# A change to a kernel

A Trainium2 kernel in raw Bass. Each change is traced through the code before it is run; then its result is given, and at the end why.

## The inputs

From the reference program:

~~~python
kernel_name = 'mk_cond_resid_d2_seqx_r2_c152d2'
~~~

The reference program's inputs, by name, type and shape:

~~~text
x: float32 [4, 1024, 1024]
fside_BxSx1_0: float32 [4, 1024, 1]
cond_2048: float32 [4, 1024]
L1_cond_W_emb: float32 [1024, 2048]
L1_cond_b_emb: float32 [2048]
L1_cond_g_norm: float32 [1024]
L1_cond_W_qkv: float32 [1024, 3072]
L1_cond_g_q: float32 [64]
L1_cond_g_k: float32 [64]
L1_cond_W_out: float32 [1024, 1024]
~~~

## The kernel

This version passes the check below. Parts that the changes do not touch are left out, as marked.

~~~python
from contextlib import ExitStack
import concourse.bass as bass
from concourse import mybir
F32 = mybir.dt.float32
F32R = mybir.dt.float32r
BF16 = mybir.dt.bfloat16
I32 = mybir.dt.int32
U8 = mybir.dt.uint8
ALU = mybir.AluOpType
ACT = mybir.ActivationFunctionType
AX = mybir.AxisListType.X
P = 128
LOWEST = -3.4028234663852886e38
SIGN = -2147483648
def wait(e, sem, value):
    if not isinstance(value, int) or value > 0:
        e.wait_ge(sem, value)
def wait_apart(e, sem, value, passed):
    e.wait_ge(sem, value)
    if not isinstance(value, int):
        e.sem_inc(passed, 1)
def cond_block(nc, x, s_in, cond, w_emb, b_emb, g_norm, w_qkv, g_q, g_k, w_out, out, ctx):
    B, N, D = x.shape
    T = N // P
    KT = D // P
    DH = g_q.shape[0]
    HEADS = D // DH
    PAIRS = HEADS // 2
# ... lines 29 to 32 left out
    EPS = 1e-6
    HALF = N // 2
# ... lines 35 to 37 left out
    def sem(name):
        return ctx.enter_context(nc.semaphore(name))
    def sb(name, shape, dt=F32):
        return ctx.enter_context(nc.sbuf_tensor(name, shape, dt))
# ... lines 42 to 44 left out
    sq = sb("sq", [P, 4, DH])
    qkn = sb("qkn", [P, 2, 6, DH])
# ... lines 47 to 58 left out
    small = {n: sb(n, [P, w]) for n, w in dict(
        ss=8, rs=8, half4=4, rl=T, kmx=T, knm=T, kz=T, krz=T, kw=T, cnt=8, tot4=4, tot=1, neq=1, reach=1,
        pre=1, r0=1, rank=1, carry=1, ssx=T, rsx=T).items()}
    ss, rs, half4, rl = (small[n] for n in ("ss", "rs", "half4", "rl"))
# ... lines 63 to 78 left out
    vh = inner.enter_context(nc.sbuf_tensor("vh", [P, 2, T, 2, DH + 1], F32R))
    vl = inner.enter_context(nc.sbuf_tensor("vl", [P, 2, T, 2, DH + 1], F32R))
# ... lines 81 to 88 left out
    inner.enter_context(nc.sbuf_tensor("below_wf", [P, N], F32))
    wf = inner.enter_context(nc.sbuf_tensor("wf", [P, KT, 3, P], F32))
    vhf = inner.enter_context(nc.sbuf_tensor("vhf", [P, 2, T, 2, DH + 1], F32))
    inner.enter_context(nc.sbuf_tensor("below_wo", [P, 2 * T * 2 * (DH + 1)], F32))
# ... lines 93 to 97 left out
    inner.enter_context(nc.sbuf_tensor("below_xtmp", [P, N], F32))
# ... lines 99 to 102 left out
    inner.enter_context(nc.sbuf_tensor("below_xlo", [P, KT * N + 3 * N], F32))
    xlo = inner.enter_context(nc.sbuf_tensor("xlo", [P, 6, HALF], F32R))
    inner.enter_context(nc.sbuf_tensor("below_xlo2", [P, 2 * N], F32))
# ... lines 106 to 118 left out
        return x67[:, t - 6, :] if t >= 6 else xin[side(b)][:, t % 2, :]
    def low_at(k):
        return xlo[:, k, :] if k < 6 else xlo2[:, k - 6, :]
    def full_at(k):
        return xtmp[:, k, :] if k < 6 else pf[:, 2, (k - 6) * HALF:(k - 5) * HALF]
    def tri(b):
        return scn[side(b)][:, 3 * P:4 * P]
    params = spare[0:NC + 24, 0:P]
    gqk = spare[:, 2 * P:3 * P].rearrange("p (a d) -> p a d", a=2)
    w_full, w_high, w_low = (a[:].rearrange("p k s c -> p (k s c)") for a in (wf, wh, wl))
    tb = otok[:].rearrange("p t c -> p (t c)")
    mask = xr[1][:].rearrange("p a n -> p (a n)").bitcast(BF16)
    ones = stage[:].rearrange("p a n -> p (a n)").bitcast(BF16)[:, 0:HALF]
    mask_cuts = [0, 3072, 5632, 7168, T * N]
    cond_rows = pf[0:B, 0:2, :]
    xres, yout = pf[:, 0, :], pf[:, 1, :]
    pst = ctx.enter_context(nc.psum_tensor("pst", [P, 4, HALF], F32))
    ppv = ctx.enter_context(nc.psum_tensor("ppv", [P, 2, HALF], F32))
    pax = ctx.enter_context(nc.psum_tensor("pax", [P, 2, HALF], F32))
    paxr = pax[:].bitcast(F32R)
    d_par, d_wemb, d_gqk, d_s, d_tb, d_w, d_wo = (
        sem(n) for n in ("d_par", "d_wemb", "d_gqk", "d_s", "d_tb", "d_w", "d_wo"))
    d_key = [sem(f"d_key{t}") for t in range(T)]
    d_xin = [sem(f"d_xin{t}") for t in range(2)]
    d_x67 = [sem(f"d_x67{t}") for t in range(2)]
    d_x1 = [sem(f"d_x1{t}") for t in range(2)]
    d_res = [sem(f"d_res{t}") for t in range(2)]
    d_y = [sem(f"d_y{t}") for t in range(2)]
    c_pool, c_cst, c_par, c_parT, c_cnd, c_rows, c_cndT = (
        sem(n) for n in ("c_pool", "c_cst", "c_par", "c_parT", "c_cnd", "c_rows", "c_cndT"))
    k_max, k_key, k_exp, k_diag = sem("k_max"), sem("k_key"), sem("k_exp"), sem("k_diag")
    passed = sem("passed")
    y_mask, y_sum, y_up = sem("y_mask"), sem("y_sum"), sem("y_up")
    z_init, z_cnt, z_sum, z_tot, z_up = (sem(n) for n in ("z_init", "z_cnt", "z_sum", "z_tot", "z_up"))
    f_dve, f_tri, f_x1, f_sq, f_rs, f_xr, f_xt, f_ev = (
        sem(n) for n in ("f_dve", "f_tri", "f_x1", "f_sq", "f_rs", "f_xr", "f_xt", "f_ev"))
# ... lines 155 to 160 stand in the diff
    o_wi, o_mm, o_add = sem("o_wi"), sem("o_mm"), sem("o_add")
    d_ost, d_oe = sem("d_ost"), sem("d_oe")
    d_oin = [sem(f"d_oin{t}") for t in range(2)]
    w_h, w_l, f_lo, c_one, a_vs = (sem(n) for n in ("w_h", "w_l", "f_lo", "c_one", "a_vs"))
    d_wst, d_w2, d_wos, c_tri = sem("d_wst"), sem("d_w2"), sem("d_wos"), sem("c_tri")
    d_xst = sem("d_xst")
    d_xl = [sem(f"d_xl{r}") for r in range(2)]
    oT_scr = nc.dram_tensor("oT_scr", [D, N], F32, kind="Internal").ap()
    xl_scr = nc.dram_tensor("xl_scr", [T, P, KT * P], F32, kind="Internal").ap()
    xl_parts = xl_scr.rearrange("t p (k c) -> p t k c", k=KT)
    w_scr = nc.dram_tensor("w_scr", [PAIRS, P, 2, KT * 3 * P], F32, kind="Internal").ap()
    wo_scr = nc.dram_tensor("wo_scr", [P, KT, N], F32, kind="Internal").ap()
    oT_pairs = oT_scr.rearrange("(i p) n -> p i n", p=P)
    x_v = x.rearrange("b (p t) n -> b p t n", t=T)
    out_v = out.rearrange("b (p t) n -> b p t n", t=T)
    wqkv_v = w_qkv.rearrange("(k p) (s i c) -> p k s i c", p=P, s=3, i=PAIRS)
    def qkv_bank(alone, t):
        return ppv[:, 0, :] if alone and t % 2 else pax[:, 0, :]
    def row_banks(hh, alone=False):
        return pst[:, 2:4, :] if hh else pax if alone else pst[:, 0:2, :]
    def evicted(hh):
        return heads_t if hh else ostg
    def max_banks(alone, j):
        return ppv if alone and (j + j // T) % 2 else pax
    early = xhf[:, 0:KT - 1, HALF:N]
    def late(b, t):
        at = heads_t[:] if t % 2 else vhf[:, b % 2].rearrange("p t h d -> p (t h d)")
        return at[:, 0:(KT - 1) * P].rearrange("p (k c) -> p k c", c=P)
    def heads_of(b, k, t):
        if k == KT - 1:
            return ostg[:, t * P:(t + 1) * P]
        return early[:, k, t * P:(t + 1) * P] if t < 4 else late(b, t)[:, k, :]
    CST = 2
    class Sync:
        def __init__(self, e):
            self.e = e
# ... lines 197 to 222 left out
        def full_w(self, n):
            wait(self.e, d_wst, 32 * n)
# ... lines 225 to 260 left out
        def boundary(self, ob, fb, kb):
# ... lines 262 to 274 left out
            for t in range(T):
# ... lines 276 to 282 left out
                if fb is not None and t == 0:
                    wait(e, c_cnd, int(ob is None))
# ... lines 285 to 325 left out
        def pair(self, b, i, par, search, prep, first):
            e, gp = self.e, PAIRS * b + i
            if first:
# ... lines 329 to 331 left out
            if prep:
                for t in range(2):
                    self.load_xl(gp + 1, t)
            if not first:
# ... lines 336 to 339 left out
            if prep:
                for t in range(2, T):
                    self.load_xl(gp + 1, t)
                wait_apart(e, a_qkv, T * (gp + 2), passed)
# ... lines 344 to 360 left out
    class Pool:
        def __init__(self, e):
            self.e = e
        def setup(self):
# ... lines 365 to 375 left out
            e.memset(vh[:].bitcast(F32).rearrange("p a t h d -> p (a t h) d")[:, :, DH:DH + 1], 1.0).then_inc(c_one, 1)
            e.memset(vl[:].bitcast(F32).rearrange("p a t h d -> p (a t h) d")[:, :, DH:DH + 1], 0.0).then_inc(c_one, 1)
            e.sem_inc(t_lo, CST)
            e.wait_ge(d_gqk, 32)
            e.tensor_tensor(gain_qk[:], gqk[:, 0, :], gqk[:, 1, :], ALU.mult).then_inc(a_g, 1)
# ... lines 381 to 386 left out
            for k in range(KT):
                cols = slice(k * P, (k + 1) * P)
                w = e.tensor_tensor(wo[0][:, k, cols], wo[0][:, k, cols], ident, ALU.add)
            w.then_inc(o_wi, 1)
        def split_w(self, n, c):
            e, cols = self.e, slice(c * N, (c + 1) * N)
            e.wait_ge(w_h, 3 * n + c + 1)
            e.tensor_tensor(w_low[:, cols], w_full[:, cols], w_high[:, cols].bitcast(F32),
                            ALU.subtract).then_inc(w_l, 1)
        def low(self, gp, hh, kt):
            e, w = self.e, T * (2 * gp + hh) + kt
            e.wait_ge(t_ex, CST + w + 1)
            e.tensor_tensor(pl[:, w % 3, :], pf[:, w % 3, :], ph[:, w % 3, :].bitcast(F32),
                            ALU.subtract).then_inc(t_lo, 1)
        def keys_tile(self, b, t):
            e, k = self.e, T * b + t
            wait_apart(e, k_key, 3 * k + 3, passed)
            e.affine_select(out=keys[:, t, :], in_=keys[:, t, :], compare_op=ALU.not_equal, fill=LOWEST,
                            base=t, pattern=[[-1, N]], channel_multiplier=T).then_inc(k_diag, 1)
            wait_apart(e, k_diag, k + 1, passed)
        def search_alone(self, b):
            pass
        def feature_scale(self, b, t):
            e, n = self.e, T * b + t
            e.wait_ge(f_sq, n + 1)
            e.tensor_scalar(rsx[:, t:t + 1], ssx[:, t:t + 1], 1.0 / D, EPS, ALU.mult, ALU.add).then_inc(f_rs, 1)
            e.wait_ge(f_rs, 2 * n + 1)
            e.tensor_tensor(rsx[:, t:t + 1], rsx[:, t:t + 1], half4[:, 0:1], ALU.pow).then_inc(f_rs, 1)
        def feature_low(self, b, g, k):
            e, cols = self.e, slice(g * HALF, (g + 1) * HALF)
            e.wait_ge(f_ev, 2 * KT * b + KT * g + k + 1)
            e.tensor_tensor(low_at(k), full_at(k), xh[:, k, cols].bitcast(F32), ALU.subtract).then_inc(f_lo, 1)
        def boundary(self, ob, fb, kb):
# ... lines 420 to 427 left out
                e.affine_select(out=tri(fb), in_=tri(fb), compare_op=ALU.is_gt, fill=0.0, base=0,
                                pattern=[[1, P]], channel_multiplier=-1).then_inc(c_tri, 1)
            for t in range(4):
                self.feature_scale(fb, t)
            for k in range(KT):
                self.feature_low(fb, 0, k)
                if k == 3:
                    self.feature_scale(fb, 4)
            self.feature_scale(fb, 5)
            self.prep_tile(gp, 0, fb % 2)
            self.feature_scale(fb, 6)
            self.prep_tile(gp, 1, fb % 2)
            self.feature_scale(fb, 7)
            self.prep_scale(gp, 2)
            for k in range(2):
                self.feature_low(fb, 1, k)
            self.prep_scale(gp, 3)
            for k in range(2, KT):
                self.feature_low(fb, 1, k)
            self.prep_parts(gp, 2, fb % 2)
            self.prep_parts(gp, 3, fb % 2)
            for t in range(4, T):
                self.prep_tile(gp, t, fb % 2)
            if kb is not None:
                for t in range(T):
                    self.keys_tile(kb, t)
            if fb == 0:
                for c in range(3):
                    self.split_w(1, c)
        def minus_row(self, b, par):
            e = self.e
            e.wait_ge(a_row, 2 * b + 1)
            e.memset(sA[par][DH:DH + 1, 2:4, :].bitcast(F32), -1.0).then_inc(a_row, 1)
            e.wait_ge(a_row, 2 * b + 2)
        def zero_row(self, gp, par):
# ... lines 463 to 502 stand in the diff
                    e.wait_ge(o_mm, 2 * T * b)
                    ones_col = vh[:].bitcast(F32).rearrange("p a t h d -> p a (t h) d")[:, 1 - par, :, DH:DH + 1]
                    e.memset(ones_col, 1.0).then_inc(c_one, 1)
                    e.wait_ge(c_one, b + 2)
                else:
                    e.wait_ge(w_l, 6)
                self.minus_row(b, 1 - par)
            if prep:
                e.wait_ge(t_pv, CST + 2 * T * gp)
                if gp + 1 < PAIRS:
                    e.wait_ge(w_l, 3 * (gp + 2))
                e.wait_ge(a_zero, gp + 1)
# ... lines 515 to 528 stand in the diff
                if prep and gp + 2 < PAIRS and t in (10, 12, 14):
                    self.split_w(gp + 2, (t - 10) // 2)
        def finish(self):
            pass
    class Scalar:
        def __init__(self, e):
            self.e = e
        def setup(self):
            e = self.e
            for t in range(T):
                self.keys_tile(0, t)
            e.wait_ge(c_pool, 3)
            e.activation(carry[:], half4[:, 0:1], ACT.Copy).then_inc(t_ex, CST)
            e.wait_ge(c_par, 1)
            e.activation(paramsT[:], pax[:, 0, 0:NC + 24], ACT.Copy).then_inc(c_parT, 1)
            for c in range(3):
                self.split_w(0, c)
        def split_w(self, n, c):
            e, cols = self.e, slice(c * N, (c + 1) * N)
            e.wait_ge(d_w, 48 * (n + 1))
            e.activation(w_high[:, cols], w_full[:, cols], ACT.Copy).then_inc(w_h, 1)
        def keys_tile(self, b, t):
            e, k = self.e, T * b + t
            e.wait_ge(k_max, 2 * k + 2)
            e.activation(keys[:, t, :], keys[:, t, :], ACT.Exp, bias=knm[:, t:t + 1],
                         accum_out=kz[:, t:t + 1]).then_inc(k_exp, 1)
        def search_alone(self, b):
            e = self.e
            e.wait_ge(c_cnd, 1)
            e.activation(cond_rows[:, 0, :], pst[0:B, 2:4, :].rearrange("b a n -> b (a n)"), ACT.Copy)
            e.activation(cond_rows[:, 1, :], ppv[0:B, :, :].rearrange("b a n -> b (a n)"), ACT.Copy).then_inc(c_rows, 1)
        def feature_squares(self, b, t):
            e = self.e
            e.wait_ge(f_x1, T * b + t + 1)
            e.activation(tb, x_at(b, t), ACT.Square, accum_out=ssx[:, t:t + 1]).then_inc(f_sq, 1)
        def feature_rows(self, b, t):
# ... lines 565 to 568 left out
            e.activation(xr[side(b)][:, t % 4, :], x_at(b, t), ACT.Copy,
# ... lines 570 to 580 left out
        def boundary(self, ob, fb, kb):
# ... lines 582 to 600 left out
            self.prep_tile(gp, par, 0, True)
            self.feature_squares(fb, 6)
            self.prep_tile(gp, par, 1, True)
# ... lines 604 to 606 left out
            self.prep_tile(gp, par, 2, True)
            self.prep_tile(gp, par, 3, True)
# ... lines 609 to 613 left out
                e.wait_ge(d_x1[j], 16 * (T // 2) * (fb + 1))
            if ob is None:
                e.wait_ge(d_wos, 16)
            self.stack_tile(gp, par, 0)
            self.stack_tile(gp, par, 1)
            self.rows_below(gp, par)
            if kb is not None:
                self.keys_tile(kb, 0)
                self.keys_tile(kb, 1)
            for t in range(4, T):
                self.prep_tile(gp, par, t, True)
                self.stack_tile(gp, par, t - 2)
                if kb is not None:
                    for k in ([2], [3, 4], [5, 6], [7])[t - 4]:
                        self.keys_tile(kb, k)
            self.stack_tile(gp, par, 6)
            self.stack_tile(gp, par, 7)
            if fb == 0:
                for c in range(3):
                    self.split_w(1, c)
            self.max_row(gp, par, 0, True)
        def rows_below(self, gp, par):
            e, some = self.e, allp[DH:DH + 1, None, :].broadcast_to([1, 2 * T, P])
            for hh, row, done in ((2, -1.0, a_row), (0, 0.0, a_zero)):
                e.activation(sA[par][DH:DH + 1, hh:hh + 2, :].rearrange("p a (t n) -> p (a t) n", t=T), some, ACT.Copy,
                             scale=0.0, bias=row).then_inc(done, 1)
        def search_tot(self, z, bank=0):
            e = self.e
            e.wait_ge(z_sum, z + 1)
            wait(e, z_up, 3 * z)
            e.activation(tot4[:], pax[:, bank, 6 * DH:6 * DH + 4], ACT.Copy, accum_out=tot[:]).then_inc(z_tot, 1)
        def prep_tile(self, gp, par, t, alone=False, z=None):
            e, u = self.e, T * gp + t
            bank = qkv_bank(alone, t)
            e.wait_ge(a_qkv, u + 1)
            if z is not None:
# ... lines 650 to 660 stand in the diff
            src = pax[:, 1, :].rearrange("p (h c) -> p h c", h=4)
            cols = slice(t * P, (t + 1) * P)
            e.activation(sB[par][:, :, cols], src, ACT.Copy)
            e.activation(sA[par][0:DH, 2:4, cols], src[DH:P, 2:4, :], ACT.Copy)
            e.activation(sA[par][0:DH, 0:2, cols], src[0:DH, 0:2, :], ACT.Copy).then_inc(a_ev, 1)
        def max_row(self, gp, par, hh, alone=False):
            e = self.e
            e.wait_ge(m_row, 2 * gp + hh + 1)
            e.activation(sA[par][DH:DH + 1, hh, :],
                         row_banks(hh, alone)[DH:DH + 1, :, :].rearrange("p a b -> p (a b)"), ACT.Copy).then_inc(m_ev, 1)
        def exp(self, gp, hh, kt, b=None):
            e, w = self.e, T * (2 * gp + hh) + kt
            e.wait_ge(t_st, w + 1)
            e.wait_ge(t_pv, CST + w - 2)
            src = pst[:, 2 * (kt % 2):2 * (kt % 2) + 2, :].rearrange("p a b -> p (a b)")
            e.activation(ph[:, w % 3, :], src, ACT.Exp, scale=DH ** -0.5).then_inc(t_eh, 1)
            if b and w % 3 == 0:
                e.wait_ge(o_add, 2 * T * b)
            if b and w % 3 == 1:
                for c in range(2):
                    e.wait_ge(d_y[c], 16 * T * b)
            e.activation(pf[:, w % 3, :], src, ACT.Exp, scale=DH ** -0.5).then_inc(t_ex, 1)
        def out_move(self, gp, hh, stored):
            e, g = self.e, 2 * gp + hh
            e.wait_ge(t_pv, CST + T * (g + 1))
            if hh == 0:
                e.wait_ge(d_ost, 32 * stored + 16)
            e.activation(evicted(hh)[0:DH + 1, :], ppv[0:DH + 1, :, :].rearrange("p a b -> p (a b)"),
                         ACT.Copy).then_inc(t_mv, 1)
        def out_rows(self, gp, h):
            e = self.e
            e.wait_ge(t_ot, 2 * gp + h + 1)
            e.activation(ostg[:, h * HALF:(h + 1) * HALF], pax[:, 1, :], ACT.Copy).then_inc(t_oe, 1)
        def pair(self, b, i, par, search, prep, first):
            e, gp = self.e, PAIRS * b + i
            z = STEPS * b + 4 * i
            before = [step_before(b, i, t) if search else None for t in range(T)]
            new = b if first else None
            if first:
# ... lines 700 to 704 left out
            if prep:
                self.prep_tile(gp + 1, 1 - par, 0)
            self.exp(gp, 0, 1, new)
            if not first:
                self.out_rows(gp - 1, 0)
            self.exp(gp, 0, 2, new)
            if not first:
                self.out_rows(gp - 1, 1)
            if prep:
                self.prep_tile(gp + 1, 1 - par, 1)
            self.exp(gp, 0, 3)
            if prep:
                self.stack_tile(gp + 1, 1 - par, 0)
                self.prep_tile(gp + 1, 1 - par, 2, z=before[2])
                self.stack_tile(gp + 1, 1 - par, 1)
            for t in range(2, T - 1):
                if prep:
                    self.prep_tile(gp + 1, 1 - par, t + 1, z=before[t + 1])
# ... lines 723 to 725 left out
                if search and not prep and t == 2:
                    self.search_tot(z)
            if prep:
                self.stack_tile(gp + 1, 1 - par, T - 2)
            self.out_move(gp, 0, (PAIRS - 1) * b + i)
            if search and not prep:
                self.search_tot(z + 1)
            if prep:
                self.stack_tile(gp + 1, 1 - par, T - 1)
            self.exp(gp, 1, 1)
            for t in range(T, 2 * T - 2):
                self.exp(gp, 1, t + 2 - T)
                if prep and gp + 2 < PAIRS and t in (8, 10, 12):
                    self.split_w(gp + 2, (t - 8) // 2)
                if search and not prep and t == 11:
                    self.search_tot(z + 2)
            if prep:
                self.max_row(gp + 1, 1 - par, 0)
            self.out_move(gp, 1, None)
            if search and not prep:
# ... lines 746 to 748 left out
    class Vector:
# ... lines 750 to 761 left out
        def conditioning(self):
# ... lines 763 to 766 left out
            e.tensor_tensor(gain[:], pax[:, 1, 0:16 * B].rearrange("p (k b) -> p k b", b=B), bias,
                            ALU.add).then_inc(c_cndT, 1)
            e.wait_ge(c_cndT, 1)
            g = paramsT[:, NC + 16:NC + 24].unsqueeze(2).broadcast_to([P, KT, B])
            e.scalar_tensor_tensor(gain[:, 0:KT, :], gain[:, 0:KT, :], 1.0, g, ALU.add, ALU.mult).then_inc(c_cndT, 1)
        def keys_first(self, b, t):
            e, k, c = self.e, T * b + t, slice(t, t + 1)
            e.wait_ge(d_key[t], 16 * (b + 1))
            e.tensor_reduce(kmx[:, c], keys[:, t, :], axis=AX, op=ALU.max).then_inc(k_max, 1)
            e.wait_ge(k_max, 2 * k + 1)
            e.tensor_scalar(knm[:, c], kmx[:, c], -1.0, None, ALU.mult).then_inc(k_max, 1)
        def keys_last(self, b, t):
            e, k, c = self.e, T * b + t, slice(t, t + 1)
# ... lines 780 to 783 left out
            e.scalar_tensor_tensor(kw[:, c], krz[:, c], 1.0 / N ** 0.5, s_sb[:, bass.ds(b, 1), t],
                                   ALU.mult, ALU.mult).then_inc(k_key, 1)
            e.wait_ge(d_tb, 16 * (b + 1))
            e.wait_ge(k_key, 3 * k + 2)
            e.scalar_tensor_tensor(keys[:, t, :], tb[:], kw[:, c], keys[:, t, :], ALU.mult, ALU.mult).then_inc(k_key, 1)
        def search_init(self, b, alone=False):
            e = self.e
            e.wait_ge(k_diag, T * (b + 1))
            e.memset(prefix, 0 if alone else -1)
            e.memset(reach[:], float(N * N))
            if alone:
# ... lines 795 to 798 left out
        def search_count(self, z, c):
# ... lines 800 to 802 left out
            e.tensor_scalar(trash[:], kv, thr_f, None, ALU.is_ge, ALU.add,
# ... lines 804 to 814 left out
        def search_alone(self, b):
# ... lines 816 to 819 left out
            with e.Fori(0, STEPS // UNROLL) as q:
                for r in range(UNROLL):
# ... lines 822 to 840 left out
                    e.tensor_reduce(tot[:], pst[:, 0, :], axis=AX, op=ALU.add).then_inc(y_up, 1)
                    e.wait_ge(y_up, n + 5)
                    e.tensor_scalar(acc[:], tot[:], TOPK - 0.5, None, ALU.is_ge).then_inc(y_up, 1)
                    wait_apart(e, y_up, n + 6, passed)
                    e.copy_predicated(reach[:], acc[:], tot[:])
                    e.copy_predicated(state[:], acc[:].broadcast_to([P, 3]), ahead[:, 1, :]).then_inc(y_up, 1)
                    wait_apart(e, y_up, n + 7, passed)
        def ties(self, b, c):
# ... lines 849 to 852 left out
            e.tensor_scalar(trash[:], kv[:, c * CHUNK:(c + 1) * CHUNK], thr_f, None, ALU.is_equal,
                            ALU.add, accum_out=cnt[:, 4 + c:5 + c]).then_inc(f_dve, 1)
        def ranks(self, b):
            e, n = self.e, F_STEPS * b
            e.wait_ge(f_tri, b + 1)
            e.tensor_reduce(neq[:], ppv[:, 0, 4:8], axis=AX, op=ALU.add).then_inc(f_dve, 1)
            e.tensor_reduce(pre[:], ppv[:, 0, 0:4], axis=AX, op=ALU.add).then_inc(f_dve, 1)
            e.wait_ge(f_dve, n + 6)
            e.scalar_tensor_tensor(r0[:], pre[:], neq[:], reach[:], ALU.subtract, ALU.add).then_inc(f_dve, 1)
            e.wait_ge(f_dve, n + 7)
            e.tensor_scalar(rank[:], r0[:], -1.0, float(TOPK), ALU.mult, ALU.add).then_inc(f_dve, 1)
# ... lines 864 to 910 left out
                    self.add_half(ob, 12)
            self.add_half(ob, 13)
            for j in range(2 * T):
                self.row_max(gp, j, True)
                if j in (6, 13):
                    self.add_half(ob, 14 + (j > 6))
        def finalise_tile(self, b, t):
            e, n, r = self.e, F_STEPS * b + 8 + 4 * t, side(b)
            if t > 0:
                e.tensor_copy(carry[:], scn[r][:, N - 1:N]).then_inc(f_dve, 1)
            else:
                e.memset(carry[:], 0.0).then_inc(f_dve, 1)
            wait(e, f_x1, T * b + t)
            e.tensor_scalar(eqm[r][:], keys[:, t, :], thr_f, None, ALU.is_equal).then_inc(f_dve, 1)
            e.wait_ge(f_dve, n + 2)
            e.tensor_tensor_scan(scn[r][:], eqm[r][:], eqm[r][:], carry[:], ALU.add, ALU.max).then_inc(f_dve, 1)
            e.wait_ge(f_dve, n + 3)
            e.scalar_tensor_tensor(eqm[r][:], scn[r][:], rank[:], eqm[r][:], ALU.is_le, ALU.mult).then_inc(f_dve, 1)
            if t < 6:
                e.wait_ge(d_xin[t % 2], 16 * (3 * b + t // 2 + 1))
            else:
                e.wait_ge(d_x67[t % 2], 16 * (b + 1))
            e.scalar_tensor_tensor(x_at(b, t), keys[:, t, :], thr_f, x_at(b, t),
                                   ALU.is_gt, ALU.add).then_inc(f_x1m, 1)
            e.wait_ge(f_dve, n + 4)
            e.wait_ge(f_x1m, T * b + t + 1)
            e.tensor_tensor(x_at(b, t), x_at(b, t), eqm[r][:], ALU.add).then_inc(f_x1, 1)
        def add_half(self, b, q):
            if b is None:
                return
            e, t, c = self.e, q // 2, q % 2
            e.wait_ge(o_mm, 2 * T * b + q + 1)
            e.wait_ge(d_res[c], 16 * (T * b + t + 1))
            wait(e, d_y[c], 16 * (T * b + t))
            cols = slice(c * HALF, (c + 1) * HALF)
# ... lines 946 to 954 stand in the diff
                e.wait_ge(m_s, v + c + 1)
                e.tensor_reduce(mx2[:, j // T, j % T, c:c + 1], max_banks(alone, j)[:, c, :], axis=AX,
                                op=ALU.max).then_inc(m_mx, 1)
            if j % T == T - 1:
                e.wait_ge(m_mx, v + 2)
                e.tensor_reduce(mz[:, j // T, DH:DH + T], mx2[:, j // T, :, :], axis=AX, op=ALU.max).then_inc(m_cb, 1)
        def normalise(self, gp, hh):
            e, g = self.e, 2 * gp + hh
            e.wait_ge(t_tk, g + 1)
            ov = ppv[:, :, 0:4 * (DH + 1)].rearrange("p a (q d) -> p a q d", q=4)
            rv = rl[:].rearrange("p (a q) -> p a q", a=2)
            e.reciprocal(rv, ov[:, :, :, DH]).then_inc(t_rl, 1)
            e.wait_ge(t_rl, g + 1)
            for a in range(2):
                i = e.tensor_tensor(otok[:, 4 * a:4 * a + 4, hh * DH:(hh + 1) * DH], ov[:, a, :, 0:DH],
                                    rv[:, a, :].unsqueeze(2).broadcast_to([P, 4, DH]), ALU.mult)
            i.then_inc(t_on, 1)
        def pair(self, b, i, par, search, prep, first):
            gp = PAIRS * b + i
            if search and first:
                self.search_init(b + 1)
            z = STEPS * b + 4 * i
            before = [step_before(b, i, t) if search else None for t in range(T)]
            if not first:
                self.normalise(gp - 1, 0)
            if before[0] is not None:
                self.search_update(before[0])
            if not first:
                self.normalise(gp - 1, 1)
            for t in range(T):
                if prep:
# ... lines 986 to 991 stand in the diff
                    self.search_count(z + t // 2, 2 * (t % 2) + 1)
            if prep:
                for j in range(2 * T):
                    self.row_max(gp + 1, j)
            else:
                self.normalise(gp, 0)
                if search:
                    self.search_update(z + 3)
        def finish(self):
            pass
    class Tensor:
        def __init__(self, e):
            self.e = e
        def setup(self):
            e = self.e
            e.wait_ge(d_par, 48)
            e.wait_ge(c_pool, 4)
            e.transpose(pax[:, 0, 0:NC + 24], params, ident[0:NC + 24, 0:NC + 24]).then_inc(c_par, 1)
            e.wait_ge(c_parT, 1)
            e.wait_ge(c_cst, 1)
            e.matmul(ppv[:, 1, 0:P], ident, ident, start=True, stop=True).then_inc(t_pv, CST)
        def search_alone(self, b):
            e = self.e
            e.wait_ge(c_pool, 7)
            cuts = mask_cuts[1:]
            def sums(z):
                for j in range(T * N // HALF):
                    c = sum(j * HALF >= cut for cut in cuts)
                    e.wait_ge(y_mask, len(cuts) * z + c + 1)
                    i = e.matmul(pst[:, 0, :], ones[:, 0:P], mask[:, j * HALF:(j + 1) * HALF],
                                 start=(j == 0), stop=(j == T * N // HALF - 1))
                i.then_inc(y_sum, 1)
            with e.Fori(0, STEPS // UNROLL - 1) as q:
                for r in range(UNROLL):
                    sums(UNROLL * q + r)
                    for _ in range(WARM):
# ... lines 1028 to 1034 left out
            for j in range(2 * KT):
                i = e.transpose(pax[:, 1, j * B:(j + 1) * B], rows[:, j * P:(j + 1) * P], ident[0:B, 0:B])
# ... lines 1037 to 1067 left out
        def boundary(self, ob, fb, kb):
# ... lines 1069 to 1082 left out
            self.prep_tile(gp, 0, True)
            self.prep_tile(gp, 1, True)
            self.project(ob, 10)
            self.transpose_tile(gp, 0)
            self.prep_tile(gp, 2, True)
            self.prep_tile(gp, 3, True)
# ... lines 1089 to 1092 left out
            self.prep_tile(gp, 4, True)
            self.transpose_tile(gp, 2)
            self.prep_tile(gp, 5, True)
            self.transpose_tile(gp, 3)
            self.prep_tile(gp, 6, True)
            self.project(ob, 12, 5, 8)
            self.transpose_tile(gp, 4)
            self.prep_tile(gp, 7, True)
# ... lines 1101 to 1116 left out
        def before(self, b):
            e = self.e
            e.wait_ge(f_dve, F_STEPS * b + 4)
            wait(e, c_tri, 2 * b)
            e.matmul(ppv[:, 0, 0:4], tri(b), cnt[:, 4:8], start=True, stop=True)
            e.matmul(ppv[:, 0, 4:8], allp[:], cnt[:, 4:8], start=True, stop=True).then_inc(f_tri, 1)
        def features(self, b, g, ob, q):
            e = self.e
            e.wait_ge(f_xr, T * b + 4 * g + 4)
            if g:
                e.wait_ge(a_v, T * PAIRS * b + 4)
            for k in range(KT):
                n = 2 * KT * b + KT * g + k
                if k > 1 or g:
                    e.wait_ge(f_ev, n - 1)
                for j in range(4):
                    i = e.transpose(ppv[:, k % 2, j * P:(j + 1) * P], xr[side(b)][:, j, k * P:(k + 1) * P], ident)
                i.then_inc(f_xt, 1)
                self.project(ob, q, k, k + 1)
        def project(self, b, q, lo=0, hi=KT):
            if b is None:
                return
            e, t, c = self.e, q // 2, q % 2
            if lo == 0:
                if t >= 4 and c == 0:
                    e.wait_ge(d_oin[t % 2], 16 * (2 * b + t // 2 - 1))
                if q >= 4:
                    e.wait_ge(o_add, 2 * T * b + q - 3)
            for k in range(lo, hi):
                i = e.matmul(pst[:, q % 4, :], heads_of(b, k, t), wo[b % 2][:, k, c * HALF:(c + 1) * HALF],
                             start=(k == 0), stop=(k == KT - 1), skip_group_check=True)
            if hi == KT:
                i.then_inc(o_mm, 1)
        def prep_tile(self, gp, t, alone=False, z=None, lo=0, hi=3 * KT):
            e, u, b = self.e, T * gp + t, gp // PAIRS
            if lo == 0:
                if t == 0 and gp < PAIRS:
                    e.wait_ge(w_l, 3 * (gp + 1))
                elif t == 0:
                    e.wait_ge(d_w2, 32 * (gp - PAIRS + 1))
                elif t > 1 or not alone:
                    e.wait_ge(a_v, u - 1 if alone else u)
                if alone and t == 0:
                    e.wait_ge(f_ev, 2 * KT * b + KT)
                elif alone and t == 4:
                    e.wait_ge(f_ev, 2 * KT * (b + 1))
            for n in range(lo, hi):
                m, k = n // KT, n % KT
                if n == 2 * KT and alone:
                    e.wait_ge(f_lo, 2 * KT * b + KT * (t // 4 + 1))
                elif n == 2 * KT:
                    e.wait_ge(d_xl[t % 2], 16 * (T * (gp - b - 1) // 2 + t // 2 + 1))
                low = low_at(k)[:, (t % 4) * P:(t % 4 + 1) * P] if alone else xl[:, t % 2, k, :]
                a, w = ((xh[:, k, t * P:(t + 1) * P], wh), (xh[:, k, t * P:(t + 1) * P], wl), (low, wh))[m]
                i = e.matmul(qkv_bank(alone, t)[:, 0:6 * DH], a, w[:, k, :, :].rearrange("p s c -> p (s c)"),
                             start=(n == 0), stop=(n == 3 * KT - 1), skip_group_check=True)
            if hi == 3 * KT:
                i.then_inc(a_qkv, 1)
                if z is not None:
                    self.search_sum(z)
        def search_sum(self, z, bank=0):
            e = self.e
            e.wait_ge(z_cnt, CST + 4 * z + 4)
            e.matmul(pax[:, bank, 6 * DH:6 * DH + 4], allp[:], cnt[:, 0:4], start=True, stop=True).then_inc(z_sum, 1)
        def transpose_tile(self, gp, t):
            e, u = self.e, T * gp + t
            e.wait_ge(a_lo, u + 1)
            if t > 0:
                e.wait_ge(a_ev, u)
            for h in range(4):
                i = e.transpose(paxr[:, 1, h * P:(h + 1) * P], stage[:, h, :], identr[:])
            i.then_inc(a_tr, 1)
        def score_max(self, gp, par, j, alone=False):
# ... lines 1190 to 1195 stand in the diff
                e.wait_ge(m_ev, 2 * gp + 1)
            hh, qt = j // T, j % T
            for c in range(2):
                if j == T and alone or j and not alone:
                    e.wait_ge(m_mx, v + c - 1)
                elif alone and j > 1 and j != T + 1:
                    e.wait_ge(m_mx, v + c - 3)
                e.matmul(max_banks(alone, j)[:, c, :], sA[par][0:DH + 1, hh, qt * P:(qt + 1) * P],
                         sA[par][0:DH + 1, 2 + hh, c * HALF:(c + 1) * HALF], start=True, stop=True).then_inc(m_s, 1)
        def max_row(self, gp, hh, alone=False):
            e = self.e
            e.wait_ge(m_cb, 2 * gp + hh + 1)
            for q in range(T):
                i = e.matmul(row_banks(hh, alone)[0:DH + 1, q // 4, (q % 4) * P:(q % 4 + 1) * P],
                             mz[:, hh, q:q + DH + 1], identr[:], start=True, stop=True)
            i.then_inc(m_row, 1)
        def scores(self, gp, par, hh, kt):
            e, w = self.e, T * (2 * gp + hh) + kt
            if kt == 0:
                e.wait_ge(m_ev, 2 * gp + hh + 1)
            e.wait_ge(t_ex, CST + w - 1)
            for m, (op, k) in enumerate(((sA[par], DH + 1), (sB[par], P))):
                for c in range(2):
                    i = e.matmul(pst[:, 2 * (kt % 2) + c, :], op[0:k, 2 + hh, kt * P:(kt + 1) * P],
                                 op[0:k, hh, c * HALF:(c + 1) * HALF], start=(m == 0), stop=(m == 1),
                                 skip_group_check=True)
            i.then_inc(t_st, 1)
# ... lines 1223 to 1229 stand in the diff
                else:
                    e.wait_ge(t_on, CST + 2 * gp)
            e.wait_ge(t_eh, w + 1)
            for m, v in enumerate((vh, vl)):
                for c in range(2):
                    e.matmul(ppv[0:DH + 1, c, :], v[:, par, kt, hh, :], ph[:, w % 3, c * HALF:(c + 1) * HALF],
                             start=(kt == 0 and m == 0), stop=False, skip_group_check=True)
            e.wait_ge(t_lo, CST + w + 1)
            for c in range(2):
                if c and between is not None:
                    between()
                i = e.matmul(ppv[0:DH + 1, c, :], vh[:, par, kt, hh, :], pl[:, w % 3, c * HALF:(c + 1) * HALF],
                             start=False, stop=(kt == T - 1), skip_group_check=True)
            i.then_inc(t_pv, 1)
        def out_tokens(self, gp, hh):
            e, g = self.e, 2 * gp + hh
            e.wait_ge(t_mv, 2 * gp + 2)
            e.wait_ge(t_on, CST + g)
            for q in range(T):
                c = (q % 4) * (DH + 1)
                i = e.transpose(ppv[:, q // 4, c:c + DH + 1], evicted(hh)[0:DH + 1, q * P:(q + 1) * P],
                                ident[0:DH + 1, 0:DH + 1])
            i.then_inc(t_tk, 1)
        def out_rows(self, gp, h):
            e = self.e
            if h == 0:
                e.wait_ge(t_on, CST + 2 * gp + 2)
            else:
                e.wait_ge(t_oe, 2 * gp + 1)
            for t in range(4):
                i = e.transpose(pax[:, 1, t * P:(t + 1) * P], otok[:, 4 * h + t, :], ident)
            i.then_inc(t_ot, 1)
        def pair(self, b, i, par, search, prep, first):
            e, gp = self.e, PAIRS * b + i
            z = STEPS * b + 4 * i
# ... lines 1265 to 1271 left out
            slots = {8: [None, 0, 1], 9: [2, 3, None], 10: [4, 5, None], 11: [6, 7, None], 12: [8, 9, None],
                     13: [10, 11, None], 14: [12, 13, "row"], 15: [14, 15, None]} if prep else {}
            if first and b > 0:
                e.wait_ge(o_add, 2 * T * b - 2)
            self.scores(gp, par, 0, 0)
            if not first:
# ... lines 1278 to 1281 left out
            if prep:
                self.prep_tile(gp + 1, 0, hi=12)
            if not first:
                self.out_tokens(gp - 1, 1)
            e.wait_ge(t_ex, CST + 2 * T * gp)
            if first and b > 0:
                e.wait_ge(o_add, 2 * T * b)
            self.max_row(gp, 1)
            if prep:
                self.prep_tile(gp + 1, 0, lo=12)
# ... lines 1292 to 1295 left out
            if not first:
                self.out_rows(gp - 1, 0)
            for t in range(2 * T):
                gap = slots.get(t, [None] * 3)
                if t + 2 < 2 * T and not (prep and t == 1):
# ... lines 1301 to 1303 left out
                if t == 0 and not first:
                    self.out_rows(gp - 1, 1)
                if prep and t == 0:
                    self.prep_tile(gp + 1, 1)
                    self.scores(gp, par, 0, 3)
                    self.prep_tile(gp + 1, 2, hi=8)
                    if not first:
                        e.wait_ge(t_oe, 2 * gp)
                    self.transpose_tile(gp + 1, 0)
                    self.prep_tile(gp + 1, 2, z=before[2], lo=8)
                if prep and t == 1:
                    self.transpose_tile(gp + 1, 1)
                if prep and 1 <= t <= T - 3:
                    self.prep_tile(gp + 1, t + 2, z=before[t + 2])
                    self.transpose_tile(gp + 1, t + 1)
                if prep and t == T - 1:
                    self.transpose_tile(gp + 1, T - 1)
                fill(gap[2])
                if search and not prep and t in (2, 7, 11):
# ... lines 1323 to 1330 left out
    f_x1m = sem("f_x1m")
# ... lines 1332 to 1375 left out
~~~

## The check

Each version is built for the chip and then run in the instruction-level simulator with its race detector on. The run must end, and the outputs must be finite and agree with the reference within bounds. A version can fail by a data race, a semaphore race, a deadlock, NaN or inf, wrong values, a read of memory that it has not written, or a refusal by the build. The simulator fills memory that was never written with NaN and refuses most reads of bytes that still belong to an earlier tile.

## Change 1, to the kernel above

~~~diff
--- before.py
+++ after.py
@@ -155,6 +155,7 @@
     a_qkv, a_sq, a_v, a_ss, a_rs, a_hi, a_lo, a_tr, a_ev, a_row, a_zero, a_g, a_qk = (
         sem(n) for n in ("a_qkv", "a_sq", "a_v", "a_ss", "a_rs", "a_hi", "a_lo", "a_tr", "a_ev", "a_row",
                          "a_zero", "a_g", "a_qk"))
+    a_ms = sem("a_ms")
     m_s, m_mx, m_cb, m_row, m_ev = (sem(n) for n in ("m_s", "m_mx", "m_cb", "m_row", "m_ev"))
     t_st, t_eh, t_ex, t_lo, t_pv, t_mv, t_tk, t_rl, t_on, t_ot, t_oe = (
         sem(n) for n in ("t_st", "t_eh", "t_ex", "t_lo", "t_pv", "t_mv", "t_tk", "t_rl", "t_on", "t_ot", "t_oe"))
@@ -463,40 +464,41 @@
             e = self.e
             e.memset(sA[par][DH:DH + 1, 0:2, :].bitcast(F32), 0.0).then_inc(a_zero, 1)
             e.wait_ge(a_zero, gp + 1)
-        def prep_tile(self, gp, t, par):
+        def prep_tile(self, gp, t, par, alone=True):
             self.prep_scale(gp, t)
-            self.prep_parts(gp, t, par)
+            self.prep_parts(gp, t, par, alone)
         def prep_scale(self, gp, t):
             e, u = self.e, T * gp + t
             cols = slice(4 * (t % 2), 4 * (t % 2) + 4)
             qk = qkn[:, t % 2, 0:4]
-            wait_apart(e, a_ss, u + 1, passed)
-            e.tensor_scalar(rs[:, cols], ss[:, cols], 1.0 / DH, EPS, ALU.mult, ALU.add).then_inc(a_rs, 1)
-            e.wait_ge(a_rs, 4 * u + 1)
+            wait_apart(e, a_ms, u + 1, passed)
             e.tensor_tensor(rs[:, cols], rs[:, cols], half4[:], ALU.pow).then_inc(a_rs, 1)
             wait_apart(e, a_qk, u + 1, passed)
-            e.wait_ge(a_rs, 4 * u + 2)
+            e.wait_ge(a_rs, 3 * u + 1)
             e.tensor_tensor(qk, qk, rs[:, cols].unsqueeze(2).broadcast_to([P, 4, DH]), ALU.mult).then_inc(a_rs, 1)
-            e.wait_ge(a_rs, 4 * u + 3)
+            e.wait_ge(a_rs, 3 * u + 2)
             e.tensor_tensor(qk[:, 0:2, :], qk[:, 0:2, :], gain_qk[:].unsqueeze(1).broadcast_to([P, 2, DH]),
                             ALU.mult).then_inc(a_rs, 1)
-        def prep_parts(self, gp, t, par):
+        def prep_parts(self, gp, t, par, alone=True):
             e, u = self.e, T * gp + t
             st, qk, v = stage, qkn[:, t % 2, 0:4], qkn[:, t % 2, 4:6]
             wait(e, a_tr, u)
-            e.wait_ge(a_rs, 4 * u + 4)
+            e.wait_ge(a_rs, 3 * u + 3)
             e.tensor_copy(st[:, 0:2, 0:DH], qk[:, 0:2, :])
             e.tensor_copy(st[:, 2:4, DH:P], qk[:, 2:4, :]).then_inc(a_hi, 1)
             e.wait_ge(a_hi, u + 1)
             e.tensor_tensor(st[:, 0:2, DH:P], qk[:, 0:2, :], st[:, 0:2, 0:DH].bitcast(F32), ALU.subtract)
             e.tensor_tensor(st[:, 2:4, 0:DH], qk[:, 2:4, :], st[:, 2:4, DH:P].bitcast(F32),
                             ALU.subtract).then_inc(a_lo, 1)
-            e.wait_ge(a_v, u + 1)
-            e.tensor_tensor(vl[:, par, t, :, 0:DH], v, vh[:, par, t, :, 0:DH].bitcast(F32),
-                            ALU.subtract).then_inc(a_vs, 1)
+            if alone:
+                e.wait_ge(a_v, u + 1)
+                e.tensor_tensor(vl[:, par, t, :, 0:DH], v, vh[:, par, t, :, 0:DH].bitcast(F32),
+                                ALU.subtract).then_inc(a_vs, 1)
         def pair(self, b, i, par, search, prep, first):
             e, gp = self.e, PAIRS * b + i
-            e.wait_ge(a_vs, T * (gp + 1))
+            e.wait_ge(a_lo, T * (gp + 1))
+            if first:
+                e.wait_ge(a_vs, T * (b + 1))
             e.wait_ge(t_lo, CST + 2 * T * gp)
             if first:
                 if b > 0:
@@ -515,14 +517,14 @@
                 self.zero_row(gp + 1, 1 - par)
             self.low(gp, 0, 0)
             if prep:
-                self.prep_tile(gp + 1, 0, 1 - par)
+                self.prep_tile(gp + 1, 0, 1 - par, False)
             self.low(gp, 0, 1)
             self.low(gp, 0, 2)
             if prep:
-                self.prep_tile(gp + 1, 1, 1 - par)
+                self.prep_tile(gp + 1, 1, 1 - par, False)
             for t in range(2, T):
                 if prep:
-                    self.prep_tile(gp + 1, t, 1 - par)
+                    self.prep_tile(gp + 1, t, 1 - par, False)
                 self.low(gp, (t + 1) // T, (t + 1) % T)
             for t in range(T + 1, 2 * T):
                 self.low(gp, 1, t - T)
@@ -650,11 +652,16 @@
                 self.search_tot(z)
             wait(e, a_ss, u)
             e.activation(sq[:].rearrange("p h d -> p (h d)"), bank[:, 0:4 * DH], ACT.Square).then_inc(a_sq, 1)
+            vp, qp = bank[:, 4 * DH:6 * DH].rearrange("p (h d) -> p h d", h=2), qkn[:, t % 2].rearrange("p h d -> p (h d)")
+            if not alone:
+                e.activation(vh[:, par, t, :, 0:DH], vp, ACT.Copy)
             wait(e, a_lo, u - 1)
-            wait(e, a_vs, u - 1)
-            e.activation(qkn[:, t % 2].rearrange("p h d -> p (h d)"), bank[:, 0:6 * DH], ACT.Copy).then_inc(a_qk, 1)
-            e.activation(vh[:, par, t, :, 0:DH], bank[:, 4 * DH:6 * DH].rearrange("p (h d) -> p h d", h=2),
-                         ACT.Copy).then_inc(a_v, 1)
+            if alone:
+                wait(e, a_vs, T * (gp // PAIRS) + t - 1)
+                e.activation(qp, bank[:, 0:6 * DH], ACT.Copy).then_inc(a_qk, 1)
+                e.activation(vh[:, par, t, :, 0:DH], vp, ACT.Copy).then_inc(a_v, 1)
+            else:
+                e.activation(qp[:, 0:4 * DH], bank[:, 0:4 * DH], ACT.Copy).then_inc(a_qk, 1)
         def stack_tile(self, gp, par, t):
             e, u = self.e, T * gp + t
             e.wait_ge(a_tr, u + 1)
@@ -946,9 +953,18 @@
             e.tensor_tensor(yout[:, cols], pst[:, q % 4, :], xres[:, cols], ALU.add).then_inc(o_add, 1)
         def prep_sums(self, gp, t):
             e, u = self.e, T * gp + t
+            cols = slice(4 * (t % 2), 4 * (t % 2) + 4)
             e.wait_ge(a_sq, u + 1)
-            wait(e, a_rs, 4 * u - 7)
-            e.tensor_reduce(ss[:, 4 * (t % 2):4 * (t % 2) + 4], sq[:], axis=AX, op=ALU.add).then_inc(a_ss, 1)
+            e.tensor_reduce(ss[:, cols], sq[:], axis=AX, op=ALU.add).then_inc(a_ss, 1)
+            wait(e, a_rs, 3 * u - 4)
+            e.wait_ge(a_ss, u + 1)
+            e.tensor_scalar(rs[:, cols], ss[:, cols], 1.0 / DH, EPS, ALU.mult, ALU.add).then_inc(a_ms, 1)
+        def value_low(self, gp, par, t):
+            e, u = self.e, T * gp + t
+            e.wait_ge(a_qk, u + 1)
+            v = pax[:, 0, 4 * DH:6 * DH].rearrange("p (h d) -> p h d", h=2)
+            e.tensor_tensor(vl[:, par, t, :, 0:DH], v, vh[:, par, t, :, 0:DH].bitcast(F32),
+                            ALU.subtract).then_inc(a_v, 1)
         def row_max(self, gp, j, alone=False):
             e, v = self.e, 4 * T * gp + 2 * j
             for c in range(2):
@@ -986,6 +1002,8 @@
                     self.prep_sums(gp + 1, t)
                 if t > 0 and before[t] is not None:
                     self.search_update(before[t])
+                if prep:
+                    self.value_low(gp + 1, 1 - par, t)
                 if search:
                     self.search_count(z + t // 2, 2 * (t % 2))
                 if search:
@@ -1190,6 +1208,7 @@
             e, v = self.e, 4 * T * gp + 2 * j
             if j == 0:
                 e.wait_ge(a_ev, T * (gp + 1))
+                e.wait_ge(a_v, T * (gp + 1))
                 e.wait_ge(a_row, 2 * (gp // PAIRS) + 1 + (gp % PAIRS > 0))
                 e.wait_ge(a_zero, gp + 1)
             elif alone and j == T + 1:
@@ -1223,7 +1242,10 @@
         def values(self, gp, par, hh, kt, between=None):
             e, w = self.e, T * (2 * gp + hh) + kt
             if kt == 0:
-                e.wait_ge(a_vs, T * (gp + 1))
+                if gp % PAIRS:
+                    e.wait_ge(a_v, T * (gp + 1))
+                else:
+                    e.wait_ge(a_vs, T * (gp // PAIRS + 1))
                 e.wait_ge(c_one, gp // PAIRS + 1 + (gp % PAIRS > 0 or gp == 0))
                 if hh:
                     e.wait_ge(t_mv, 2 * gp + 1)
~~~

### Trace

1. The hunks, in order.
 - New semaphore `a_ms`.
 - Pool `prep_scale` loses the mean step, waits on `a_ms`, and counts `a_rs` by 3 per tile. `prep_parts` writes `vl` only if `alone`. `Pool.pair` waits on `a_lo`, plus `a_vs` when `first`. Its three prep calls pass False.
 - Scalar `prep_tile`: outside the boundary it copies V from PSUM to `vh` first, then only `0:4*DH` into `qkn`, with no `a_v`.
 - Vector `prep_sums` gains the mean step into `rs`; a new `value_low` reads `pax` bank 0 and writes `vl`, incrementing `a_v`. Its call is added to the pair loop.
 - Tensor `score_max` and `values` get new waits.

2. `a_rs` counts. Pool does three increments per tile: pow, multiply, gain. For u=0, the wait before the multiply is 1, before the gain 2, and `prep_parts` waits 3. For u=9 these are 28, 29, 30, with 27 already there. In the boundary, `prep_scale(gp, 3)` runs before `prep_parts(gp, 2)`; the lower threshold is then already met, in Pool's own order. The counts agree.

3. Is `rs` overwritten while Pool still uses it? Vector waits `3 * u - 4` = 3(u-2)+2 before writing. That is tile u-2's multiply, the last reader of `rs`; the gain step reads `qk` and `gain_qk`. For u=0 and 1 the value is negative and skipped; for u=2 it is 2. Closed. Pool's pow waits `a_ms >= u + 1`, so it reads the finished mean.

4. Is `ss` safe? The mean step waits `e.wait_ge(a_ss, u + 1)`, which closes the same-engine read-after-write that the Trainium skill's Vector page warns of. The reduce for u rewrites columns that the mean step of u-2 read, with no wait naming it. Both are on Vector, the read issued first, and the Vector page states that the next op does not start until the pipe empties; a whole tile's work lies between. In the pair, Tensor's `a_v >= u` before projection u also puts it behind `value_low` of u-1. In the boundary it is covered too: the mean step of u-1 waits `a_ss >= u`, and the reduce of u-1 that makes this count is issued after the mean step of u-2.

5. Boundary semaphores. Scalar's `a_vs` wait becomes `T * (gp // PAIRS) + t - 1`. Pool now adds `a_vs` eight times per batch, so for b=1, t=2 the value is 9: tile 0 of that batch has read `qkn[:, 0, 4:6]`. For b=0, t=2 it is 1. Right. All `Pool.boundary` calls use the default True, so `vl` is still written there for the first pair.

6. `a_v` now has two incrementing engines. Could the increments mix? Scalar adds 8 in a boundary, Vector 8 in each prepared pair. Vector's first increment waits on `a_qk` from a Scalar copy issued after its boundary increments. Scalar's next boundary increment follows an `a_qkv` from Tensor, which already passed `score_max`'s `a_v >= T * (gp + 1)` for the last prepared pair. So each threshold is met by one determined increment. With T=8, the pair after gp=0 counts 9 to 16, and its `score_max` wait is 16.

7. Does `value_low` read finished data? It waits `a_qk >= u + 1`. Scalar writes `vh` ahead of the incrementing `qkn` copy, and the Trainium skill's PSUM page gives Scalar as strict FIFO, so `vh` is done. `pax` bank 0 holds V in columns `4*DH:6*DH`. Operands: one PSUM input, one SBUF input, SBUF output, shapes [P, 2, DH] throughout. This is legal for Vector, which may take one tensor input from PSUM.

8. Bank conflict on `pax` bank 0?
 - Scalar's square, V copy and QK copy precede `a_qk`. Its next read of bank 0 is in the next `prep_tile`, gated by `a_qkv`.
 - Tensor's next projection waits `a_v >= u`, that is, after tile u-1's Vector read. For t=0 the preceding tile was covered by the added `score_max` wait.
 - `search_sum(z)` writes columns `6*DH` of bank 0 just after the projection. Scalar's `search_tot(z)` waits `z_sum` before its reads, and Vector follows Scalar.
 - Transposes and `out_rows` use bank 1, and `stack_tile` reads bank 1. `score_max` c=0 writes bank 0, behind `a_v >= T * (gp + 1)`.
 No overlap appears.

9. `vl` reuse. Except in a first pair, the slot `1 - par` was read by pair gp-1. Vector runs `normalise(gp - 1, 1)` first; it waits `t_tk`, which follows `t_mv`, which follows `t_pv` for all of gp-1. For a first pair with b>0, the boundary and last normalises stand behind that. The ones column is at index DH, outside `0:DH`. `values` waits `a_v` for later pairs and `a_vs >= T * (gp // PAIRS + 1)` for first pairs; `a_v` also carries `vh`. `Pool.pair`'s lost `a_vs` wait guarded no later Pool read of `vl`.

10. Does moving `a_v` to Vector close a cycle? Tensor's projection 1 now needs `value_low` 0, which needs both normalises of gp-1. `out_tokens(gp - 1, 1)` is issued between the halves of projection 0, so before it. `search_update(before[0])` needs a sum and a tot in omitted lines; however Vector's `prep_sums` 0 already had to follow it, and projection 2 already depended on that through `a_ss`.
 For t=2, Scalar's tot needs `search_count` of t=0 and 1; these stand behind `value_low` 0 and 1, which need projections 0 and 1 only. Projection 2's `a_v` wait comes before `search_sum`, so that is consistent. For t=5, Scalar's QK copy needs `a_lo` of tile 3, hence `a_tr` of tile 2; Tensor issues transpose 2 ahead of projection 4. Vector's stronger `a_rs` wait needs Pool's tile t-2 multiply, whose `a_qk` Scalar issued before the `a_sq` of t. No cycle.

11. `qkn` columns 4 and 5 outside the boundary: nobody reads them, since `v` in `prep_parts` is used only under `if alone`. The QK copy keeps `wait(e, a_lo, u - 1)`, which covers the Pool readers of tile u-2. Values are unchanged: V comes straight from the same PSUM words.

12. Weighed together, every new edge has a matching wait, and the counts hold for first, middle and last tiles. The riskiest access is `value_low`'s read of `pax` bank 0, closed by `a_qk` before it and by Tensor's `a_v` waits after it; the unnamed `ss` rewrite is covered by the `a_ss` wait of the mean step of u-1. The forecast is a pass, with the omitted search lines as the remaining uncertainty.

Verdict before the run: it passes the check (chance of passing: 82 in 100).

### Result

The version passed the check. It also gave the right result on a Trainium2 chip.

## Why change 1 passed

A near version failed with a data race:

~~~text
PsumBankConflict: PSUM bank conflict (core 0): DVE READ(pax) and the earlier Activation READ(pax) both use PSUM bank 6, partitions 0-31, and nothing orders them: the earlier instruction is Activation instruction #131 and engine DVE is only synchronized with Activation instructions through #130.
Prior Instruction I-6989 : ACT Activation wait:S[a_lo]>=7 out=[dt.float32@qkn_set:[[768, 128], [1, 256]]] in=[dt.float32@pax_set:[[1024, 128], [1, 256]], 0, 1, 0] func=ActivationFunctionType.Copy  update:S[a_qk]++1
[cut]
~~~

From that version to this one:

~~~diff
--- before.py
+++ after.py
@@ -156,5 +156,5 @@
         sem(n) for n in ("a_qkv", "a_sq", "a_v", "a_ss", "a_rs", "a_hi", "a_lo", "a_tr", "a_ev", "a_row",
                          "a_zero", "a_g", "a_qk"))
-    a_ms, a_vh = sem("a_ms"), sem("a_vh")
+    a_ms = sem("a_ms")
     m_s, m_mx, m_cb, m_row, m_ev = (sem(n) for n in ("m_s", "m_mx", "m_cb", "m_row", "m_ev"))
     t_st, t_eh, t_ex, t_lo, t_pv, t_mv, t_tk, t_rl, t_on, t_ot, t_oe = (
@@ -655,5 +655,5 @@
             vp, qp = bank[:, 4 * DH:6 * DH].rearrange("p (h d) -> p h d", h=2), qkn[:, t % 2].rearrange("p h d -> p (h d)")
             if not alone:
-                e.activation(vh[:, par, t, :, 0:DH], vp, ACT.Copy).then_inc(a_vh, 1)
+                e.activation(vh[:, par, t, :, 0:DH], vp, ACT.Copy)
             wait(e, a_lo, u - 1)
             if alone:
@@ -962,5 +962,5 @@
         def value_low(self, gp, par, t):
             e, u = self.e, T * gp + t
-            e.wait_ge(a_vh, u + 1 - T * (gp // PAIRS + 1))
+            e.wait_ge(a_qk, u + 1)
             v = pax[:, 0, 4 * DH:6 * DH].rearrange("p (h d) -> p h d", h=2)
             e.tensor_tensor(vl[:, par, t, :, 0:DH], v, vh[:, par, t, :, 0:DH].bitcast(F32),
@@ -1175,6 +1175,4 @@
                 elif t > 1 or not alone:
                     e.wait_ge(a_v, u - 1 if alone else u)
-                    if not alone:
-                        e.wait_ge(a_qk, u)
                 if alone and t == 0:
                     e.wait_ge(f_ev, 2 * KT * b + KT)
@@ -1211,4 +1209,5 @@
             if j == 0:
                 e.wait_ge(a_ev, T * (gp + 1))
+                e.wait_ge(a_v, T * (gp + 1))
                 e.wait_ge(a_row, 2 * (gp // PAIRS) + 1 + (gp % PAIRS > 0))
                 e.wait_ge(a_zero, gp + 1)
~~~

`value_low` could most easily have broken. It is a new Vector read of `pax[:, 0, ...]`, a bank that Scalar reads three times for each prepared tile, after any `search_tot` read: the square, the V copy into `vh`, and the copy `e.activation(qp[:, 0:4 * DH], bank[:, 0:4 * DH], ACT.Copy).then_inc(a_qk, 1)`. The line that keeps it right is `e.wait_ge(a_qk, u + 1)`, whose increment sits on the last of those reads.

The near version waited instead for `a_vh`, incremented by the V copy. The message names I-6989, `wait:S[a_lo]>=7`, reading 256 columns of `pax` and updating `a_qk`. That is the copy for u = 8, Activation instruction #131, while DVE was synchronized only through #130. #130 is likely the V copy.

The rule comes from the message and agrees with the Trainium skill's PSUM page: two engines may not access one bank and quadrant at once, even when both read and the columns are disjoint. `pax` bank 0 is the message's bank 6, after four banks of `pst` and two of `ppv`.

After the read, `e.wait_ge(a_v, u - 1 if alone else u)` holds the next projection, and `score_max`'s `a_v` wait covers the end of the pair. Since `a_v` follows `a_qk`, the near version's extra `a_qk` wait on Tensor is not needed.

The trace in hindsight. Step 8, with step 7, decided it: `a_qk` follows every Scalar read of the bank for that tile. Step 8's "in the next `prep_tile`" does not hold after the last tile of the last prepared pair: in a pair without `prep`, `search_tot` can read bank 0 first. It waits for `z_sum`, which Tensor raises behind `score_max`'s `a_v` wait, so the conclusion stands.

Step 4 is false in "the next op does not start until the pipe empties": the Vector page adds that a next op that is not held starts earlier. The `ss` rewrite is accepted by the checker and the chip run was right; the page's flat wording does not prove it.

Step 7 takes strict FIFO as completion order for the `vh` write; the page words it for queues, and the message's "through #130" shows that the checker counts that way.

Step 9's "last normalises" and step 10's search steps rest partly on left-out lines, including `step_before`. The pass settles the deadlock doubt for the check.

To carry over. When a second engine is given a read of a PSUM bank, make it wait for the first engine's last access to that bank, reads of other columns included, not merely for the instruction that produced its data.
